# A change to a kernel

A Trainium2 kernel in raw Bass. Each change is traced through the code before it is run; then its result is given, and at the end why.

## The inputs

From the reference program:

~~~python
kernel_name = 'mk_gnn_preln_d4_gnn_r64_a3c9f1'
~~~

The reference program's inputs, by name, type and shape:

~~~text
x: float32 [100000, 16]
src: int32 [50000]
dst: int32 [50000]
edge_attr_2: float32 [50000, 2]
edge_type_8: int32 [50000]
edge_weight: float32 [50000]
L0_gnn_weight: float32 [4, 4, 16, 16]
L1_gnn_pre_w1: float32 [16, 256]
L1_gnn_pre_b1: float32 [256]
L1_gnn_pre_w2: float32 [256, 256]
L1_gnn_pre_b2: float32 [256]
L1_gnn_conv_w: float32 [256, 256]
L1_gnn_conv_b: float32 [256]
L1_gnn_post_w1: float32 [512, 256]
L1_gnn_post_b1: float32 [256]
L1_gnn_post_w2: float32 [256, 16]
L1_gnn_post_b2: float32 [16]
L2_gnn_W1: float32 [8, 16, 32]
L2_gnn_root1: float32 [16, 32]
L2_gnn_b1: float32 [32]
L2_gnn_W2: float32 [8, 32, 16]
L2_gnn_root2: float32 [32, 16]
L2_gnn_b2: float32 [16]
~~~

## The kernel

This version passes the check below. Parts that the changes do not touch are left out, as marked.

~~~python
from contextlib import ExitStack
import concourse.bass as bass
from concourse import mybir
P = 128
NODES, EDGES, F, F2, HID, RELS, BASIS, STEPS = 100000, 50000, 16, 32, 256, 8, 4, 4
NODE_PARTS = 125
NODE_COLS = NODES // NODE_PARTS
COLS = 392
SLOTS = COLS * P
GROUP, RING = 8, 7
BODY = GROUP * RING
TURNS = COLS // BODY
FULL_PARTS = EDGES // COLS
REST = EDGES - FULL_PARTS * COLS
REC = 8
LO_BITS = 9
LO, HI = 1 << LO_BITS, 256
PAD_KEY = 196 << LO_BITS
# ... lines 19 to 24 left out
fp32, fp16, bf16, i32 = mybir.dt.float32, mybir.dt.float16, mybir.dt.bfloat16, mybir.dt.int32
# ... lines 26 to 28 left out
class Chain:
    def __init__(self, eng, sem, turn=None, per_turn=0, before=0):
        self.eng, self.sem, self.n = eng, sem, before
        self.turn, self.per_turn = turn, per_turn
    def do(self, ins):
        ins.then_inc(self.sem, 1)
        self.n += 1
        return self
    def sync(self):
        base = 0 if self.turn is None else self.turn * self.per_turn
        self.eng.wait_ge(self.sem, base + self.n)
class Phase:
    spent = []
    MOST = 32
    def __init__(self, nc, name):
        self.nc, self.name, self.ctx, self.own = nc, name, ExitStack(), []
# ... lines 45 to 51 left out
    def sb(self, name, shape, dt=fp32):
        return self.ctx.enter_context(self.nc.sbuf_tensor(f"{self.name}_{name}", shape, dt))
    def ps(self, name, shape, dt=fp32):
        return self.ctx.enter_context(self.nc.psum_tensor(f"{self.name}_{name}", shape, dt))
    def sem(self, name):
        sem = self.ctx.enter_context(self.nc.semaphore(f"{self.name}_{name}"))
        self.own.append(sem.num)
        return sem
    def block(self):
        return self.ctx.enter_context(self.nc.Block())
# ... lines 62 to 66 left out
        def _(sp):
            first = 0
            for n in range(1, len(nums) + 1):
                if n == len(nums) or nums[n] != nums[n - 1] + 1:
                    sp.sem_clear(range(nums[first], nums[n - 1] + 1))
                    first = n
class PoolRing:
    def __init__(self, ctx, nc, name="all"):
        self.sems = [ctx.enter_context(nc.semaphore(f"pool_dma_{name}{g}")) for g in range(RING)]
        self.before = [0] * RING
    def done(self, eng, slot, count):
        eng.wait_ge(self.sems[slot], self.before[slot] + count)
    def end_phase(self, slots, count):
        for g in slots:
            self.before[g] += count
def node_rows(dram):
    return dram.rearrange("(p j) f -> p (j f)", p=NODE_PARTS)
def node_dma(eng, out, in_, sem):
    eng.dma_start(out[0:112], in_[0:112]).then_inc(sem, 16)
    eng.dma_start(out[112:NODE_PARTS], in_[112:NODE_PARTS]).then_inc(sem, 16)
def turns(eng, body, count=TURNS):
# ... lines 88 to 90 left out
class NormSteps:
    def __init__(self, ph, nc, s, piece, add_table, out_table):
        N = NODE_PARTS
        self.nc, self.s, self.piece = nc, s, piece
        self.src = add_table
        self.dst = node_rows(out_table)
# ... lines 97 to 102 left out
        self.landed, self.used, self.own, self.centred, self.squared, self.varied, self.rooted, self.done, self.stored, self.tick = (
            ph.sem("norm_" + n) for n in ("landed", "used", "own", "centred", "squared", "varied", "rooted", "done", "stored", "tick"))
# ... lines 105 to 108 left out
    def store(self, sp, i):
        w = self.piece * F
        sp.wait_ge(self.done, i + 1)
        node_dma(sp, self.dst[:, bass.ds(i * w, w)], self.h[:], self.stored)
    def dve(self, dve, i):
# ... lines 114 to 127 left out
        def total():
# ... lines 129 to 131 left out
            dve.sem_inc(self.tick, 1)
            nc.vector.tensor_reduce(self.mean[:], by_node(x), AX, ALU.add).then_inc(self.own, 1)
        def centre():
            dve.wait_ge(self.own, OWN * i + 2)
            wait(dve, self.done, i)
# ... lines 137 to 146 left out
        def finish():
            dve.wait_ge(self.own, OWN * i + 7)
            wait(dve, self.stored, 32 * i)
            nc.vector.scalar_tensor_tensor(out=by_node(self.h[:]), in0=by_node(self.cent[:]), scalar=0.0,
                                           in1=spread(self.inv[:]), op0=ALU.max, op1=ALU.mult).then_inc(self.done, 1)
# ... lines 152 to 161 left out
        nc = self.nc
        def square():
            act.wait_ge(self.centred, i + 1)
            wait(act, self.varied, i)
            nc.scalar.activation(self.square[:], self.cent[:], ACT.Square).then_inc(self.squared, 1)
        def root():
            act.wait_ge(self.varied, i + 1)
            nc.scalar.activation(self.root[:], self.var[:], ACT.Sqrt).then_inc(self.rooted, 1)
        return [square, root]
def wait(eng, sem, value):
    if not isinstance(value, int) or value > 0:
        eng.wait_ge(sem, value)
def setup_phase(nc, d, s):
    with Phase(nc, "su") as ph:
        keys = {n: ph.sb(n, [P, COLS], i32) for n in ("src", "dst", "typ")}
        wts = ph.sb("wts", [P, COLS])
        attr = ph.sb("attr", [P, COLS, 2])
# ... lines 179 to 193 stand in the diff
            nc.gpsimd.affine_select(out=tri[:], in_=tri[:], compare_op=ALU.is_gt, fill=0.0,
# ... lines 195 to 263 stand in the diff
            c.do(nc.vector.tensor_reduce(any_fall[:], falls[:], AX, ALU.max))
            c.sync()
            nc.vector.tensor_copy(any16[:], any_fall[:]).then_inc(found, 1)
            dve.wait_ge(counted, 1)
            c.do(nc.vector.tensor_copy(flag[:], total_ps[0:1, 0:1]))
            c.sync()
        @block.tensor
        def _(pe):
            pe.wait_ge(found, 1)
            nc.tensor.matmul(total_ps[:, 0:1], s["ones16"][:], any16[:], start=True, stop=True).then_inc(counted, 1)
def histogram_phase(nc, s, name, rec, scratch):
    with Phase(nc, name) as ph:
        ki = ph.sb("ki", [P, COLS], i32)
        digit = {"lo": ph.sb("lo", [P, COLS], i32), "hi": ph.sb("hi", [P, COLS], i32)}
        part = {n: ph.sb(n, [P, COLS], i32) for n in ("lo_a", "lo_b", "hi_a", "hi_b")}
        width = {"lo_a": 16, "lo_b": 32, "hi_a": 16, "hi_b": 16}
        hot = {n: ph.sb(n + "_hot", [P, BODY, w], fp16) for n, w in width.items()}
        zero16 = ph.sb("zero16", [P, 32], fp16)
        count_ps = {n: ph.ps(n + "_count", [16, 512]) for n in ("lo", "hi")}
        count = {"lo": ph.sb("count_lo", [16, 32]), "hi": ph.sb("count_hi", [16, 16])}
        flat = {"lo": ph.sb("flat_lo", [P, LO]), "hi": ph.sb("flat_hi", [P, HI])}
        start = ph.sb("start", [P, LO])
        start_i = ph.sb("start_i", [P, LO], i32)
        each_i = ph.sb("each_i", [P, LO], i32)
        over_i = ph.sb("over_i", [P, LO], i32)
        hot_built, hot_used, counted, flattened = ph.sem("hot_built"), ph.sem("hot_used"), ph.sem("counted"), ph.sem("flattened")
        own, taken, peown = ph.sem("own"), ph.sem("taken"), ph.sem("peown")
        split = {"lo": 32, "hi": 16}
        block = ph.block()
        @block.vector
        def _(dve):
            c = Chain(dve, own)
            c.do(nc.vector.tensor_copy(ki[:], rec[:, :, 0]))
            c.do(nc.vector.memset(zero16[:], 0.0))
            c.sync()
            c.do(nc.vector.tensor_scalar(digit["lo"][:], ki[:], LO - 1, None, ALU.bitwise_and))
# ... lines 300 to 303 left out
            c.do(nc.vector.tensor_scalar(part["lo_a"][:], digit["lo"][:], 5, None, ALU.logical_shift_right))
            c.do(nc.vector.tensor_scalar(part["lo_b"][:], digit["lo"][:], 31, None, ALU.bitwise_and))
            c.do(nc.vector.tensor_scalar(part["hi_a"][:], digit["hi"][:], 4, None, ALU.logical_shift_right))
            c.do(nc.vector.tensor_scalar(part["hi_b"][:], digit["hi"][:], 15, None, ALU.bitwise_and))
# ... lines 308 to 317 left out
            dve.wait_ge(counted, 1)
# ... lines 319 to 334 left out
        def _(pe):
# ... lines 336 to 351 left out
            last.then_inc(counted, 1)
        @block.sync
        def _(sp):
            sp.wait_ge(taken, 2)
            sp.dma_start(scratch["lo"].rearrange("(a b) -> a b", a=16), count["lo"][:]).then_inc(peown, 16)
            sp.dma_start(scratch["hi"].rearrange("(a b) -> a b", a=16), count["hi"][:]).then_inc(peown, 16)
            sp.wait_ge(peown, 32)
            sp.dma_start(flat["lo"][:], scratch["lo"].partition_broadcast(P)).then_inc(flattened, 16)
            sp.dma_start(flat["hi"][:], scratch["hi"].partition_broadcast(P)).then_inc(flattened, 16)
            sp.wait_ge(flattened, 32)
def zero_tables(sp, s, zeroed):
    n = 0
    for table in s["zero_tables"]:
        rows = node_rows(table)
        piece = 3200 if rows.shape[1] % 3200 == 0 else 3400
        for a in range(0, rows.shape[1], piece):
            node_dma(sp, rows[:, a:a + piece], s["zero"][0:NODE_PARTS, 0:piece], zeroed)
            n += 32
    for row in s["zero_rows"]:
# ... lines 371 to 376 stand in the diff
        hot = ph.sb("hot", [P, NO, buckets], fp16)
        away = ph.sb("away", [P, 2, buckets], fp16)
        seen = ph.sb("seen", [P, NO, buckets], fp16)
        junk = ph.sb("junk", [P, NJ, buckets])
        digit = ph.sb("digit", [P, COLS // SHARE])
        rank = ph.sb("rank", [P, RING, GROUP])
        rank_i = ph.sb("rank_i", [P, GROUP], i32)
        row_i = ph.sb("row_i", [P, GROUP], i32)
        col_i = ph.sb("col_i", [P, GROUP], i32)
        place = ph.sb("place", [P, RING, GROUP], i32)
        data = ph.sb("data", [P, RING, GROUP * REC])
        sums = ph.ps("sums", [P, NO, 512])
        hot_by_act, hot_by_dve, seen_added = ph.sem("hot_by_act"), ph.sem("hot_by_dve"), ph.sem("seen_added")
        summed, rank_read = ph.sem("summed"), ph.sem("rank_read")
        away_ok, made = ph.sem("away_ok"), ph.sem("made")
        placed, staged, turn_sem, own = ph.sem("placed"), ph.sem("staged"), ph.sem("turn"), ph.sem("own")
        ring = s["ring"]
# ... lines 394 to 398 left out
        block = ph.block()
        def wait_hot(eng, t, k):
            if k % SHARE == SHARE - 1:
                eng.wait_ge(hot_by_dve, t * (BODY // SHARE) + k // SHARE + 1)
            else:
                eng.wait_ge(hot_by_act, t * (BODY // SHARE * (SHARE - 1)) + k // SHARE * (SHARE - 1) + k % SHARE + 1)
        @block.vector
        def _(dve):
# ... lines 407 to 446 left out
            def index_steps(c, t, g, j, first_turn):
                def whole():
                    if not first_turn:
                        ring.done(dve, g, 16 * GROUP * t)
                    dve.wait_ge(rank_read, t * BODY + j + 1)
                    if first:
                        c.do(nc.vector.tensor_copy(rank_i[:], rank[:, g, :]))
                    else:
                        nc.vector.tensor_copy(place[:, g, :], rank[:, g, :]).then_inc(placed, 1)
# ... lines 456 to 466 left out
        def _(pe):
            def sum_columns(t, first_turn):
                for k in range(BODY):
# ... lines 470 to 474 left out
                    dst = sums[:, b, 0:buckets]
                    nc.tensor.matmul(dst, s["ones16"][:], seen[:, b, :], start=True, stop=False)
                    nc.tensor.matmul(dst, s["earlier16"][:], hot[:, b, :], start=False, stop=True).then_inc(summed, 1)
            turns(pe, sum_columns)
        @block.scalar
        def _(act):
# ... lines 481 to 484 left out
            def columns(t, first_turn):
# ... lines 486 to 494 left out
                for n, k in enumerate(mine):
# ... lines 496 to 498 left out
                    if k % GROUP == 0:
                        if not first_turn:
                            ring.done(act, g, 16 * GROUP * t)
                        nc.scalar.copy(data[:, g, :].rearrange("p (k w) -> p k w", w=REC),
                                       rec[:, bass.ds(t * BODY + g * GROUP, GROUP), :]).then_inc(staged, 1)
# ... lines 504 to 513 left out
            def _(sp):
                aside(sp)
        if norm:
            @block.sync
            def _(sp):
                norm.store(sp, 0)
                turns(sp, lambda t, first: norm.store(sp, t + 1))
                sp.wait_ge(norm.stored, 32 * (TURNS + 1))
        @block.gpsimd
        def _(pool):
            def move(t, first_turn):
                for g in range(RING):
                    pool.wait_ge(placed, RING * t + g + 1)
                    pool.sem_inc(turn_sem, 1)
                    pool.wait_ge(staged, RING * t + g + 1)
                    pool.sem_inc(turn_sem, 1)
                    for k in range(GROUP):
                        pool.indirect_dma_start(
                            out=out, out_offset=bass.IndirectOffsetOnAxis(ap=place[:, g, k:k + 1], axis=0),
                            in_=data[:, g, k * REC:(k + 1) * REC], in_offset=None).then_inc(ring.sems[g], 16)
# ... lines 534 to 537 left out
def reload_phase(nc, s, name, rec, table):
    with Phase(nc, name) as ph:
        loaded, own = ph.sem("loaded"), ph.sem("own")
        ki = ph.sb("ki", [P, COLS], i32)
        block = ph.block()
        @block.sync
        def _(sp):
            sp.dma_start(rec[:], table.rearrange("(p j) w -> p j w", j=COLS)).then_inc(loaded, 16)
        @block.vector
        def _(dve):
            dve.wait_ge(loaded, 16)
            c = Chain(dve, own)
            c.do(nc.vector.tensor_copy(ki[:], rec[:, :, 0]))
            c.sync()
            c.do(nc.vector.tensor_scalar(ki[:], ki[:], LO_BITS, None, ALU.logical_shift_right))
            c.sync()
            c.do(nc.vector.tensor_scalar(s["minus_hi"][:], ki[:], -1.0, None, ALU.mult))
            c.sync()
def enter_phase(nc):
    with Phase(nc, "enter") as ph:
        entered = ph.sem("entered")
        block = ph.block()
        @block.sync
        def _(sp):
            sp.sem_inc(entered, 1)
        @block.gpsimd
        def _(pool):
            pool.wait_ge(entered, 1)
        @block.scalar
        def _(act):
            act.wait_ge(entered, 1)
        @block.vector
        def _(dve):
            dve.wait_ge(entered, 1)
        @block.tensor
        def _(pe):
            pe.wait_ge(entered, 1)
def sort_records(nc, s, n, rec, scratch, halfway, out, aside=None, normed=None):
# ... lines 576 to 579 left out
def order_phase(nc, s, name, table, o, payload):
    with Phase(nc, name) as ph:
        rec = ph.sb("rec", [P, COLS, REC])
        before, after = ph.sb("before", [P, REC]), ph.sb("after", [P, REC])
        key = o["key"]
# ... lines 585 to 587 left out
        cleared, loaded, own, flags, turned = (ph.sem(n) for n in ("cleared", "loaded", "own", "flags", "turned"))
        block = ph.block()
        rows = table.rearrange("(p j) w -> p j w", j=COLS)
        @block.sync
        def _(sp):
            sp.dma_start(rec[:], rows).then_inc(loaded, 16)
            sp.wait_ge(cleared, 2)
            sp.dma_start(before[1:P, :], rows[0:P - 1, COLS - 1, :]).then_inc(loaded, 16)
            sp.dma_start(after[0:P - 1, :], rows[1:P, 0, :]).then_inc(loaded, 16)
        @block.vector
        def _(dve):
            nc.vector.memset(before[:], -1.0).then_inc(cleared, 1)
            nc.vector.memset(after[:], -1.0).then_inc(cleared, 1)
            dve.wait_ge(loaded, 48)
# ... lines 602 to 605 left out
            c.do(nc.vector.tensor_copy(o["other"][:], rec[:, :, 1]))
# ... lines 607 to 621 left out
            dve.sem_inc(flags, 1)
# ... lines 623 to 627 left out
        def _(pe):
            pe.wait_ge(flags, 1)
            nc.tensor.transpose(flag_ps[:, 0, :], flag[:, 0, :], s["ident"][:])
            nc.tensor.transpose(flag_ps[:, 1, :], flag[:, 1, :], s["ident"][:]).then_inc(turned, 1)
# ... lines 632 to 636 left out
        before = 0.0 if first else msgs[:, bass.ds(t * BODY - 1, 1), f]
        last = nc.vector.tensor_tensor_scan(msgs[:, cols, f], o["same"][:, cols], msgs[:, cols, f], before,
                                            ALU.mult, ALU.add)
    last.then_inc(own, 1)
def message_phase(nc, s, name, table, fin, o, wpad, weights, fout, msgs):
# ... lines 642 to 647 left out
    with Phase(nc, name) as ph:
        idx = ph.sb("idx", [P, RING, GROUP], i32)
        rows = ph.sb("rows", [P, RING, GROUP * fin])
# ... lines 651 to 655 left out
        bank_full, scaled, summed, tick = ph.sem("bank_full"), ph.sem("scaled"), ph.sem("summed"), ph.sem("tick")
        scanned, gather = ph.sem("scanned"), o["gather"]
        ring = s["ring"]
        block = ph.block()
        @block.gpsimd
        def _(pool):
            def fetch(t, first):
                for g in range(RING):
                    pool.wait_ge(staged, RING * t + g + 1)
                    pool.sem_inc(tick, 1)
                    if not first:
                        pool.wait_ge(turned, RING * (t - 1) + g + 1)
                        pool.sem_inc(tick, 1)
                    for k in range(GROUP):
                        pool.indirect_dma_start(
                            out=rows[:, g, k * fin:(k + 1) * fin], out_offset=None, in_=table,
                            in_offset=bass.IndirectOffsetOnAxis(ap=idx[:, g, k:k + 1], axis=0)).then_inc(ring.sems[g], 16)
# ... lines 673 to 728 left out
def carry_phase(nc, s, name, o, msgs, width):
    with Phase(nc, name) as ph:
# ... lines 731 to 735 left out
        own, scanned, turned, chained, back = (ph.sem(n) for n in ("own", "scanned", "turned", "chained", "back"))
        block = ph.block()
        w = width
        @block.vector
        def _(dve):
# ... lines 741 to 745 left out
            dve.sem_inc(scanned, 1)
# ... lines 747 to 751 left out
            dve.sem_inc(chained, 1)
# ... lines 753 to 760 left out
        def _(pe):
            pe.wait_ge(scanned, 1)
            nc.tensor.transpose(last_ps[0:w, 0:P], msgs[:, COLS - 1, 0:w], s["ident"][:]).then_inc(turned, 1)
            pe.wait_ge(chained, 1)
            nc.tensor.transpose(carry_ps[:, 0:w], carry_t[0:w, :], s["ident"][0:w, 0:w]).then_inc(back, 1)
def write_phase(nc, s, name, o, msgs, width, table, beside=None):
    with Phase(nc, name) as ph:
        idx = ph.sb("idx", [P, RING, GROUP], i32)
        data = ph.sb("data", [P, RING, GROUP * width])
        staged, tick = ph.sem("staged"), ph.sem("tick")
        ring = s["ring"]
        block = ph.block()
# ... lines 773 to 775 left out
        def _(act):
            def stage(t, first):
                for g in range(RING):
                    if not first:
                        ring.done(act, g, 16 * GROUP * t)
                    col = bass.ds(t * BODY + g * GROUP, GROUP)
                    nc.scalar.copy(idx[:, g, :], o["write"][:, col]).then_inc(staged, 1)
                    nc.scalar.copy(data[:, g, :].rearrange("p (k w) -> p k w", w=width), msgs[:, col, :]).then_inc(staged, 1)
            turns(act, stage)
        @block.gpsimd
        def _(pool):
            def put(t, first):
                for g in range(RING):
                    pool.wait_ge(staged, 2 * (RING * t + g + 1))
                    pool.sem_inc(tick, 1)
                    for k in range(GROUP):
                        pool.indirect_dma_start(
                            out=table, out_offset=bass.IndirectOffsetOnAxis(ap=idx[:, g, k:k + 1], axis=0),
                            in_=data[:, g, k * width:(k + 1) * width], in_offset=None,
                            bounds_check=NODES - 1, oob_is_err=False).then_inc(ring.sems[g], 16)
# ... lines 796 to 799 left out
def norm_phase(nc, s, name, add_table, out_table):
# ... lines 801 to 803 left out
    N = NODE_PARTS
    with Phase(nc, name) as ph:
        wa, wh = (F if t is None else t.shape[1] for t in (add_table, out_table))
        add = ph.sb("add", [N, 2, PIECE * wa])
# ... lines 808 to 811 left out
        own, centred, squared, varied, rooted, done = (ph.sem(n) for n in ("own", "centred", "squared", "varied", "rooted", "done"))
        landed = [ph.sem(f"landed{b}") for b in range(2)]
        stored = [ph.sem(f"stored{b}") for b in range(2)]
        used = ph.sem("used")
        block = ph.block()
        src = None if add_table is None else node_rows(add_table)
        dst = node_rows(out_table)
# ... lines 819 to 821 left out
        def _(sp):
            for i in range(NP):
                if src is not None:
                    if i >= 2:
                        sp.wait_ge(used, i - 1)
                    node_dma(sp, add[:, i % 2, :], src[:, i * PIECE * wa:(i + 1) * PIECE * wa], landed[i % 2])
        @block.vector
        def _(dve):
# ... lines 830 to 845 left out
            def scale(i):
# ... lines 847 to 861 left out
                if i >= 2:
                    dve.wait_ge(stored[i % 2], 32 * (i // 2))
# ... lines 864 to 866 left out
                nc.vector.scalar_tensor_tensor(out=res[:, :, 0:F], in0=by_node(cent[:, i % 2, :]), scalar=0.0,
                                               in1=spread(inv[:]), op0=ALU.max, op1=ALU.mult).then_inc(done, 1)
                dve.wait_ge(done, i + 1)
# ... lines 870 to 875 left out
        def _(act):
# ... lines 877 to 880 left out
            for i in range(NP):
# ... lines 882 to 885 left out
                act.wait_ge(done, i + 1)
                node_dma(act, dst[:, i * PIECE * wh:(i + 1) * PIECE * wh], h[:, i % 2, :], stored[i % 2])
            for b in range(2):
                act.wait_ge(stored[b], 32 * ((NP + 1 - b) // 2))
def basis_phase(nc, s, attr, basis, place):
    B = BASIS
    with Phase(nc, "hat") as ph:
# ... lines 893 to 897 left out
        own, set_, far, near = ph.sem("own"), ph.sem("set"), ph.sem("far"), ph.sem("near")
        block = ph.block()
        @block.vector
        def _(dve):
            dve.wait_ge(numbered, 1)
            nc.vector.tensor_copy(place, place_i[:])
            for u in range(B):
                nc.vector.memset(shift[:, u:u + 1], 1.0 - u * 2.0 / (B - 1)).then_inc(set_, 1)
            dve.wait_ge(near, 1)
            nc.vector.tensor_tensor(basis[:].rearrange("p e (u v) -> p e u v", v=B),
                                    hat[:, 0, :, :].unsqueeze(3).to_broadcast([P, COLS, B, B]),
                                    hat[:, 1, :, :].unsqueeze(2).to_broadcast([P, COLS, B, B]), ALU.mult).then_inc(own, 1)
            dve.wait_ge(own, 1)
        @block.gpsimd
        def _(pool):
            nc.gpsimd.iota(place_i[:], pattern=[[1, COLS]], base=1, channel_multiplier=COLS).then_inc(numbered, 1)
        @block.scalar
        def _(act):
            act.wait_ge(set_, B)
            for a in range(2):
                for u in range(B):
                    nc.scalar.activation(away[:, a, :, u], attr[:, :, a], ACT.Abs, bias=shift[:, u:u + 1]).then_inc(far, 1)
            act.wait_ge(far, 2 * B)
            nc.scalar.activation(hat[:], away[:], ACT.Relu, bias=s["ones"][:, 0:1], scale=-(B - 1) / 2.0).then_inc(near, 1)
def pad_phase(nc, name, tiles, places):
    with Phase(nc, name) as ph:
        zeroed, loaded = ph.sem("zeroed"), ph.sem("loaded")
        block = ph.block()
        @block.vector
        def _(dve):
            for tile in tiles:
                nc.vector.memset(tile, 0.0).then_inc(zeroed, 1)
        @block.sync
        def _(sp):
            sp.wait_ge(zeroed, len(tiles))
            for place, source in places:
                sp.dma_start(place, source).then_inc(loaded, 16)
            if places:
                sp.wait_ge(loaded, 16 * len(places))
def split_steps(nc, x, stack):
    part = lambda a, n: stack[:, :, a * F:(a + n) * F].rearrange("p c (n f) -> p c n f", f=F)
# ... lines 939 to 944 left out
class Split:
    def __init__(self, eng, own, done):
        self.eng, self.own, self.done = eng, own, done
    def start(self, steps, count):
        self.steps, self.count, self.n = steps, count, 0
    def step(self):
        last = len(self.steps) - 1
        wait(self.eng, self.own, last * self.count + self.n)
        ins = self.steps[self.n]()
        ins.then_inc(self.own if self.n < last else self.done, 1)
# ... lines 955 to 958 left out
def split_phase(nc, name, rows, width, loads, out, copies, ones=None):
    with Phase(nc, name) as ph:
        full = ph.sb("full", [rows, width])
        parts = ph.sb("parts", [rows, 3, width], bf16)
        loaded, own, split, laid = (ph.sem(n) for n in ("loaded", "own", "split", "laid"))
        block = ph.block()
        @block.sync
        def _(sp):
            for columns, source in loads:
                sp.dma_start(full[:, columns], source).then_inc(loaded, 16)
            sp.wait_ge(split, 1)
            for n in range(copies):
                sp.dma_start(out[rows * n:rows * (n + 1), :], parts[:, n % 3, :]).then_inc(laid, 16)
            sp.wait_ge(laid, 16 * copies)
        @block.vector
        def _(dve):
            if ones is not None:
                nc.vector.memset(ones, 1.0)
            dve.wait_ge(loaded, 16 * len(loads))
# ... lines 978 to 984 left out
            dve.sem_inc(split, 1)
def fold_phase(nc, s, d, w):
    H2 = HID // P
    with Phase(nc, "fold") as ph:
# ... lines 989 to 996 left out
        loaded, turned, copied, made, own = (ph.sem(n) for n in ("loaded", "turned", "copied", "made", "own"))
        block = ph.block()
# ... lines 999 to 1003 left out
        def _(sp):
            for tile, m in mats:
                sp.dma_start(tile, m.rearrange("(h p) o -> p h o", p=P)).then_inc(loaded, 16)
            for tile, v in vecs:
                for h in range(H2):
                    sp.dma_start(tile[:, h:h + 1], v[h * P:(h + 1) * P].rearrange("(p a) -> p a", a=1)).then_inc(loaded, 16)
            sp.wait_ge(loaded, 16 * (4 + 4 * H2))
# ... lines 1011 to 1031 left out
        def _(dve):
            dve.wait_ge(turned, 1)
            nc.vector.tensor_copy(pre_t[:], turn_ps[:]).then_inc(copied, 1)
            dve.wait_ge(made, 1)
            for m, n in enumerate(("msg", "self")):
                nc.vector.tensor_copy(w[n][:], prod_ps[n][:])
                nc.vector.tensor_tensor(w[n + "_b"][:], bias_ps[:, m * H2:(m + 1) * H2], bias[n][:], ALU.add)
def node_mlp_phase(nc, s, w, add_table, table, out, tiles, idx, edge_rows):
# ... lines 1040 to 1043 left out
    with Phase(nc, "nmlp") as ph:
        norm = NormSteps(ph, nc, s, R5 * NCHUNK, add_table, table)
        rows = norm.h[:].rearrange("p (k w) -> p k w", k=R5)
# ... lines 1047 to 1056 left out
        back, back_ok, tick = ph.sem("back"), ph.sem("back_ok"), ph.sem("tick")
        split, own = ph.sem("split"), ph.sem("own")
        idx_staged = ph.sem("idx_staged")
        ring = s["ring"]
        block = ph.block()
        dst = node_rows(out)
# ... lines 1063 to 1068 left out
        def _(sp):
            norm.load(sp, 0)
            norm.load(sp, 1)
            norm.store(sp, 0)
            def move(t):
                norm.load(sp, t + 1)
                norm.store(sp, t)
            with sp.Fori(1, NT - 1) as t:
                move(t)
            norm.store(sp, NT - 1)
            sp.wait_ge(norm.stored, 32 * NT)
# ... lines 1080 to 1262 left out
        made, out, landed, turned, own = (ph.sem(n) for n in ("made", "out", "landed", "turned", "own"))
        block = ph.block()
# ... lines 1265 to 1267 left out
            c.do(nc.vector.tensor_scalar(clamped[:], o["key"][:], float(NODES - 1), None, ALU.min))
# ... lines 1269 to 1277 left out
        def _(sp):
            sp.wait_ge(made, 1)
            for a, src in enumerate((o["other"], clamped, o["write"])):
                sp.dma_start(flats[a].rearrange("(p j) -> p j", j=COLS), src[:]).then_inc(out, 16)
            sp.dma_start(same_flat.rearrange("(p j) -> p j", j=COLS), same16[:]).then_inc(out, 16)
            sp.wait_ge(out, 64)
            for a in range(3):
                sp.dma_start(back[:, a, :, :], flats[a].rearrange("(b q p) -> q b p", q=Q, p=P)).then_inc(landed, 16)
            sp.wait_ge(landed, 48)
        @block.tensor
        def _(pe):
            pe.wait_ge(landed, 48)
            for a in range(3):
                for b in range(B):
                    last = nc.tensor.transpose(turned_ps[:, a, b * Q:(b + 1) * Q], back[:, a, b, :], s["ident"][0:Q, 0:Q])
            last.then_inc(turned, 1)
def edge_mlp_phase(nc, s, w, table, tiles, same_flat, out, idx, rows):
# ... lines 1295 to 1323 left out
    with Phase(nc, "emlp") as ph:
# ... lines 1325 to 1335 left out
        staged, tick, turned, rows_ok = ph.sem("staged"), ph.sem("tick"), ph.sem("turned"), ph.sem("rows_ok")
# ... lines 1337 to 1339 left out
        own = {n: ph.sem("own_" + n) for n in "mz"}
        ring = s["ring"]
        same_in = ph.sem("same_in")
        block = ph.block()
        side = {"m": 0, "z": 1}
        @block.sync
        def _(sp):
            def load(t, first):
                for b in range(2):
                    c = 2 * t + b
                    wait(sp, scanned, PIECES * c)
                    sp.dma_start(same[:], same_flat[bass.ds(c * E, E)].partition_broadcast(P)).then_inc(same_in, 16)
            turns(sp, load)
        @block.gpsimd
        def _(pool):
            def put(c, b):
                pool.wait_ge(back_ok, c + 1)
                pool.sem_inc(tick, 1)
                for k in range(CHUNK):
                    pool.indirect_dma_start(
                        out=out, out_offset=bass.IndirectOffsetOnAxis(ap=idx_out[:, b, k:k + 1], axis=0),
                        in_=res_rows[:, b, k * F:(k + 1) * F], in_offset=None,
                        bounds_check=NODES - 1, oob_is_err=False).then_inc(ring.sems[4 + b], 16)
            def fetch(kind, c, b):
                e = side[kind]
                pool.wait_ge(staged, c + 1)
                pool.sem_inc(tick, 1)
                if not isinstance(c, int) or c >= 2:
                    pool.wait_ge(split[kind], c - 1)
                    pool.sem_inc(tick, 1)
                for k in range(CHUNK):
                    pool.indirect_dma_start(
                        out=rows[:, b, e, k * F:(k + 1) * F], out_offset=None, in_=table,
                        in_offset=bass.IndirectOffsetOnAxis(ap=idx[:, b, e, k:k + 1], axis=0)).then_inc(ring.sems[2 * b + e], 16)
# ... lines 1374 to 1506 left out
        def _(dve):
# ... lines 1508 to 1587 left out
            dve.sem_inc(staged, 1)
# ... lines 1589 to 1598 left out
def count_beside(nc, s, o, kind, inverse, ph, block):
# ... lines 1600 to 1602 left out
    after = ph.sb("after", [P, COLS])
# ... lines 1604 to 1608 left out
    own, ready, turned, chained, back = (ph.sem("count_" + n) for n in ("own", "ready", "turned", "chained", "back"))
    @block.vector
    def _(dve):
# ... lines 1612 to 1616 left out
        c.do(nc.vector.tensor_scalar(in_last[:], o["key"][:], o["key"][:, COLS - 1:COLS], None, ALU.is_equal))
# ... lines 1618 to 1624 left out
        dve.sem_inc(ready, 1)
# ... lines 1626 to 1630 left out
        dve.sem_inc(chained, 1)
# ... lines 1632 to 1644 left out
        dve.sem_inc(ready, 1)
# ... lines 1646 to 1650 left out
        dve.sem_inc(chained, 1)
# ... lines 1652 to 1665 left out
    def _(pe):
        for n in range(2):
            pe.wait_ge(ready, n + 1)
            col = COLS - 1 if n == 0 else 0
            nc.tensor.transpose(edge_ps[:, 0:P], seen[:, col, :], s["ident"][:]).then_inc(turned, 1)
            pe.wait_ge(chained, n + 1)
            nc.tensor.transpose(carry_ps[:, 0:R], carry_t[:], s["ident"][0:R, 0:R]).then_inc(back, 1)
# ... lines 1673 to 1676 left out
        block = ph.block()
        @block.vector
        def _(dve):
            nc.vector.tensor_tensor(hot[:], s["iota"][:, 0:RELS].unsqueeze(1).to_broadcast([P, COLS, RELS]),
                                    kind[:].unsqueeze(2).to_broadcast([P, COLS, RELS]), ALU.is_equal).then_inc(hot_built, 1)
            dve.wait_ge(hot_built, 1)
            nc.vector.tensor_tensor(weights[:], hot[:], inverse[:].unsqueeze(2).to_broadcast([P, COLS, RELS]), ALU.mult)
def node_relation_phase(nc, s, w, table, agg, mid_table):
# ... lines 1685 to 1687 left out
    with Phase(nc, "nrel") as ph:
        rows = ph.sb("rows", [N, R5, W1])
# ... lines 1690 to 1698 left out
        mid_turned, mid_t_ok, out_made, out_ok, tick = (ph.sem(n) for n in ("mid_turned", "mid_t_ok", "out_made", "out_ok", "tick"))
        landed = [ph.sem(f"landed{k}") for k in range(R5)]
        ring = s["ring"]
        block = ph.block()
        src, agg_rows, dst = node_rows(table), node_rows(agg), node_rows(mid_table)
# ... lines 1704 to 1715 left out
        def _(sp):
            def load(t, first):
                for k in range(R5):
                    wait(sp, mid_sum, R5 * (t - 1) + k + 1)
                    node_dma(sp, rows[:, k, :], src[:, bass.ds((t * R5 + k) * W1, W1)], landed[k])
                    node_dma(sp, sums[:, k, :], agg_rows[:, bass.ds((t * R5 + k) * W2, W2)], landed[k])
            turns(sp, load, NT)
# ... lines 1723 to 1816 left out
        def _(pool):
            def store(t, first):
                for k in range(R5):
                    pool.wait_ge(mid_ok, R5 * t + k + 1)
                    pool.sem_inc(tick, 1)
                    pool.dma_start(dst[:, bass.ds((t * R5 + k) * W2, W2)], mid[:, k, :]).then_inc(ring.sems[k], 16)
            turns(pool, store, NT)
            for k in range(R5):
                ring.done(pool, k, 16 * NT)
    s["ring"].end_phase(range(5), 16 * (NODE_COLS // NCHUNK // 5))
def propagate_phase(nc, s, name, table, gather, weight, o, msgs, next_gather=None):
    width = F if next_gather is None else F + 1
    with Phase(nc, name) as ph:
        idx = ph.sb("idx", [P, RING, GROUP], i32)
        rows = ph.sb("rows", [P, RING, GROUP * width])
        staged, used, tick, scaled, scanned = (ph.sem(n) for n in ("staged", "used", "tick", "scaled", "scanned"))
        ring = s["ring"]
        block = ph.block()
        @block.gpsimd
        def _(pool):
            def fetch(t, first):
                for g in range(RING):
                    pool.wait_ge(staged, RING * t + g + 1)
                    pool.sem_inc(tick, 1)
                    if not first:
                        pool.wait_ge(used, RING * (t - 1) + g + 1)
                        pool.sem_inc(tick, 1)
                    for k in range(GROUP):
                        pool.indirect_dma_start(
                            out=rows[:, g, k * width:(k + 1) * width], out_offset=None, in_=table,
                            in_offset=bass.IndirectOffsetOnAxis(ap=idx[:, g, k:k + 1], axis=0)).then_inc(ring.sems[g], 16)
            turns(pool, fetch)
        @block.scalar
        def _(act):
            for g in range(RING):
                nc.scalar.copy(idx[:, g, :], gather[:, g * GROUP:(g + 1) * GROUP]).then_inc(staged, 1)
            def stage(t, first):
                for g in range(RING):
                    ring.done(act, g, 16 * GROUP * (t + 1))
                    nc.scalar.copy(idx[:, g, :], gather[:, bass.ds((t + 1) * BODY + g * GROUP, GROUP)]).then_inc(staged, 1)
            turns(act, stage)
# ... lines 1858 to 1872 left out
def keep_phase(nc, name, msgs, table):
    with Phase(nc, name) as ph:
        stored = ph.sem("stored")
        block = ph.block()
        @block.sync
        def _(sp):
            sp.dma_start(table[1:1 + SLOTS, :].rearrange("(p j) f -> p j f", j=COLS), msgs[:, :, 0:F]).then_inc(stored, 16)
            sp.wait_ge(stored, 16)
def finish_phase(nc, s, table, out):
    PARTS, N = 5, NODE_PARTS
    W = NODE_COLS * F // PARTS
    with Phase(nc, "fin") as ph:
        add = ph.sb("add", [N, PARTS, W])
        summed, stored = ph.sem("summed"), ph.sem("stored")
        landed = [ph.sem(f"landed{i}") for i in range(PARTS)]
        block = ph.block()
        src, dst = node_rows(table), node_rows(out)
        @block.sync
        def _(sp):
            for i in range(PARTS):
                node_dma(sp, add[:, i, :], src[:, i * W:(i + 1) * W], landed[i])
            for i in range(PARTS):
                sp.wait_ge(summed, i + 1)
                node_dma(sp, dst[:, i * W:(i + 1) * W], add[:, i, :], stored)
            sp.wait_ge(stored, 32 * PARTS)
        @block.vector
        def _(dve):
            for i in range(PARTS):
                dve.wait_ge(landed[i], 32)
                nc.vector.tensor_tensor(add[:, i, :], s["x"][0:N, i * W:(i + 1) * W], add[:, i, :], ALU.add).then_inc(summed, 1)
def graph_kernel(nc, d, out):
    ctx = ExitStack()
    internal = lambda name, shape, dt=fp32: nc.dram_tensor(name, shape, dt, kind="Internal").ap()
    tables = {n: internal("t_" + n, (NODES, w)) for n, w in
# ... lines 1907 to 1909 left out
    scratch = {"lo": internal("count_lo", (LO,)), "hi": internal("count_hi", (HI,))}
    sorted_once, sorted_src, sorted_dst = (internal(n, (SLOTS, REC)) for n in ("sorted_once", "sorted_src", "sorted_dst"))
    flats = [internal(f"flat{a}", (SLOTS,)) for a in range(3)]
    same_flat = internal("same_flat", (SLOTS,), bf16)
    with ctx:
        def sb(name, shape, dt=fp32, to=ctx):
            return to.enter_context(nc.sbuf_tensor(name, shape, dt))
        Phase.spent.clear()
        s = dict(ring=PoolRing(ctx, nc), ident=sb("ident", [P, P]), ident16=sb("ident16", [P, P], bf16), ones=sb("ones", [P, LO]), iota=sb("iota", [P, 32]), x=sb("x_nodes", [P, NODE_COLS * F]),
                 zero_tables=[tables[n] for n in ("agg0", "agg2", "agg3", "y4")], zero_rows=[t[0:1, :] for t in steps])
        s["place"] = sb("place", [P, NODE_COLS])
        orders = []
        for n in "ba":
            orders.append(dict(
                same=sb(n + "_same", [P, COLS]),
                first=sb(n + "_first", [P, COLS]), write=sb(n + "_write", [P, COLS]),
                gather=sb(n + "_gather", [P, COLS + BODY], i32), goes_on=sb(n + "_goes_on", [P, 1]),
                cross=sb(n + "_cross", [F2, P]), span=sb(n + "_span", [F2, P])))
        by_dst, by_src = orders
        weight = sb("weight", [P, COLS])
        kind, inverse = sb("kind", [P, COLS]), sb("inverse", [P, COLS])
        by_dst.update(key=sb("b_key", [P, COLS]), other=sb("b_other", [P, COLS]))
        early = ctx.enter_context(ExitStack())
        by_src.update(key=sb("a_key", [P, COLS], fp32, early), other=sb("a_other", [P, COLS], fp32, early))
        attr = sb("attr", [P, COLS, 2], fp32, early)
        with ExitStack() as part:
            t = lambda name, shape, dt=fp32: sb(name, shape, dt, part)
# ... lines 1937 to 1949 stand in the diff
                enter_phase(nc)
                sort_records(nc, dict(s, ring=PoolRing(ctx, nc, "general")), "b", s["rec_b"], scratch, sorted_once, sorted_dst)
        order_phase(nc, s, "order_a", sorted_src, by_src, [(weight[:], 2), (attr[:], (3, 5))])
        order_phase(nc, s, "order_b", sorted_dst, by_dst, [(kind[:], 2)])
        with ExitStack() as part:
            t = lambda name, shape, dt=fp32: sb(name, shape, dt, part)
            msgs = t("msgs0", [P, COLS, F + 1])
            half = part.enter_context(ExitStack())
            basis, wpad = sb("basis", [P, COLS, BASIS * BASIS], fp32, half), sb("wpad0", [P, 8, 256], fp32, half)
            basis_phase(nc, s, attr, basis, msgs[:, :, F])
            flat_w = d["L0_gnn_weight"].rearrange("u v i o -> i (u v) o")
            pad_phase(nc, "pad0", [wpad[:]],
                      [(wpad[F * q:F * (q + 1), q, :].rearrange("p (k o) -> p k o", o=F), flat_w) for q in range(8)])
            message_phase(nc, s, "msg0", tables["h0"], F, by_src, wpad, basis, F, msgs)
            half.close()
            carry_phase(nc, s, "scan0", by_src, msgs, F)
# ... lines 1966 to 1968 left out
        with ExitStack() as part:
            t = lambda name, shape, dt=fp32: sb(name, shape, dt, part)
# ... lines 1971 to 1975 left out
            for q in range(8):
                rows = slice(F * q, F * (q + 1))
                for h in range(2):
                    places.append((w["post_w2"][:, h, q, rows], d["L1_gnn_post_w2"][h * P:(h + 1) * P, :]))
                places.append((w["post_b2"][rows, :], d["L1_gnn_post_b2"].rearrange("(p a) -> p a", a=1)))
            pad_phase(nc, "pad1", [w["post_w2"][:]], places)
            split_phase(nc, "wsplit", F, HID, [(slice(0, HID), d["L1_gnn_pre_w1"])], w["stack"], 8)
            tiles = [t(f"tile_{a}", [P, COLS + BODY], i32) for a in ("src", "dst", "write")]
            tile_order_phase(nc, s, "tiles", by_dst, flats, same_flat, tiles)
            idx, edge_rows = t("edge_idx", [P, 2, 2, CHUNK], i32), t("edge_rows", [P, 2, 2, CHUNK * F])
# ... lines 1986 to 1988 left out
        with ExitStack() as part:
            t = lambda name, shape, dt=fp32: sb(name, shape, dt, part)
# ... lines 1991 to 2052 left out
~~~

## The check

Each version is built for the chip and then run in the instruction-level simulator with its race detector on. The run must end, and the outputs must be finite and agree with the reference within bounds. A version can fail by a data race, a semaphore race, a deadlock, NaN or inf, wrong values, a read of memory that it has not written, or a refusal by the build. The simulator fills memory that was never written with NaN and refuses most reads of bytes that still belong to an earlier tile. The race detector takes semaphore waits and drains, with what follows from them, as order. Queue order serves between TensorE's matmuls and transposes, except in the row-tile case below; on another engine it does not order a compute instruction's write after an earlier compute instruction's read, whatever the distance. It also counts as data races, when nothing orders them, two engines on one PSUM bank and 32-partition quadrant, reads included; two matmuls from different row tiles of one tiling mode into one bank and quadrant; and two Pool instructions in which different Q7 cores both read or both write the same 16 partitions, the cores being counted from each operand's start partition. A wait on an engine's compute instruction covers its earlier compute instructions. Most reads of SBUF or PSUM bytes last written under another tensor's name are refused, padding included.

## Change 1, to the kernel above

~~~diff
--- before.py
+++ after.py
@@ -179,15 +179,36 @@
         iota_i = ph.sb("iota_i", [P, LO], i32)
         row_i = ph.sb("row_i", [P, 1], i32)
         tri = ph.sb("tri", [P, P])
-        filled, loaded, masked = ph.sem("filled"), ph.sem("loaded"), ph.sem("masked")
+        filled, masked = ph.sem("filled"), ph.sem("masked")
+        loaded = {n: ph.sem("loaded_" + n) for n in ("src", "dst", "typ", "wts", "attr")}
         own, vown = ph.sem("own"), ph.sem("vown")
         block = ph.block()
+        full = FULL_PARTS * COLS
+        flat = {"src": (keys["src"], d["src"]), "dst": (keys["dst"], d["dst"]), "typ": (keys["typ"], d["edge_type_8"]),
+                "wts": (wts, d["edge_weight"])}
+        ea = d["edge_attr_2"]
+        def whole(eng, n):
+            tile, dram = flat[n]
+            eng.dma_start(tile[0:FULL_PARTS, :], dram[0:full].rearrange("(p j) -> p j", j=COLS)).then_inc(loaded[n], 16)
         @block.gpsimd
         def _(pool):
             nc.gpsimd.memset(s["ident"][:], 0.0).then_inc(own, 1)
             nc.gpsimd.memset(tri[:], 1.0).then_inc(own, 1)
             nc.gpsimd.iota(iota_i[:], pattern=[[1, LO]], base=0, channel_multiplier=0).then_inc(masked, 1)
             nc.gpsimd.iota(row_i[:], pattern=[[0, 1]], base=0, channel_multiplier=1).then_inc(masked, 1)
+            for m, n in enumerate(("dst", "src", "typ", "wts")):
+                tile, dram = flat[n]
+                pool.wait_ge(filled, m + 2)
+                pool.sem_inc(own, 1)
+                if m == 0:
+                    pool.dma_start(s["after"][FULL_PARTS - 1:FULL_PARTS, :],
+                                   d["dst"][full:full + 1].rearrange("(p j) -> p j", p=1)).then_inc(s["after_in"], 16)
+                pool.dma_start(tile[FULL_PARTS:FULL_PARTS + 1, 0:REST],
+                               dram[full:EDGES].rearrange("(p j) -> p j", p=1)).then_inc(loaded[n], 16)
+            pool.wait_ge(filled, 6)
+            pool.sem_inc(own, 1)
+            pool.dma_start(attr[FULL_PARTS:FULL_PARTS + 1, 0:REST, :],
+                           ea[full:EDGES, :].rearrange("(p j) w -> p j w", p=1)).then_inc(loaded["attr"], 16)
             pool.wait_ge(own, 2)
             nc.gpsimd.affine_select(out=s["ident"][:], in_=s["ident"][:], compare_op=ALU.not_equal, fill=1.0,
                                     base=0, pattern=[[-1, P]], channel_multiplier=1).then_inc(masked, 1)
@@ -195,69 +216,70 @@
                                     base=0, pattern=[[1, P]], channel_multiplier=-1).then_inc(masked, 1)
         @block.vector
         def _(dve):
+            nc.vector.memset(s["after"][:], PAD_KEY).then_inc(filled, 1)
+            nc.vector.memset(keys["dst"][:], PAD_KEY).then_inc(filled, 1)
             nc.vector.memset(keys["src"][:], PAD_KEY).then_inc(filled, 1)
-            nc.vector.memset(keys["dst"][:], PAD_KEY).then_inc(filled, 1)
             nc.vector.memset(keys["typ"][:], 0).then_inc(filled, 1)
             nc.vector.memset(wts[:], 0.0).then_inc(filled, 1)
             nc.vector.memset(attr[:], 0.0).then_inc(filled, 1)
             c = Chain(dve, vown)
-            c.do(nc.vector.memset(s["zero"][:], 0.0))
+            c.do(nc.vector.memset(s["rec_b"][:], 0.0))
             c.do(nc.vector.memset(s["rec_a"][:], 0.0))
-            c.do(nc.vector.memset(s["rec_b"][:], 0.0))
             c.do(nc.vector.memset(s["ones16"][:], 1.0))
             c.do(nc.vector.memset(s["ones"][:], 1.0))
+            c.sync()
+            dve.wait_ge(loaded["dst"], 32)
+            nc.vector.tensor_copy(s["rec_b"][:, :, 0], keys["dst"][:])
+            nc.vector.tensor_scalar(s["rec_a"][:, :, 1], keys["dst"][:], float(NODES - 1), None, ALU.min)
+            dve.wait_ge(loaded["src"], 32)
+            nc.vector.tensor_copy(s["rec_a"][:, :, 0], keys["src"][:])
+            nc.vector.tensor_scalar(s["rec_b"][:, :, 1], keys["src"][:], float(NODES - 1), None, ALU.min)
+            dve.wait_ge(loaded["typ"], 32)
+            nc.vector.tensor_copy(s["rec_b"][:, :, 2], keys["typ"][:])
+            dve.wait_ge(loaded["wts"], 32)
+            nc.vector.tensor_copy(s["rec_a"][:, :, 2], wts[:])
+            dve.wait_ge(loaded["attr"], 32)
+            nc.vector.tensor_copy(s["rec_a"][:, :, 3:5], attr[:])
             dve.wait_ge(masked, 4)
             nc.vector.tensor_copy(s["row"][:], row_i[:])
             nc.vector.tensor_copy(s["ident16"][:], s["ident"][:])
             nc.vector.tensor_copy(s["iota"][:], iota_i[:, 0:32])
             nc.vector.tensor_copy(s["iota16"][:], iota_i[:])
             nc.vector.tensor_copy(s["earlier16"][:], tri[:])
-            dve.wait_ge(loaded, 16 * 12)
-            c.sync()
-            for rec, key, other in (("rec_a", "src", "dst"), ("rec_b", "dst", "src")):
-                nc.vector.tensor_copy(s[rec][:, :, 0], keys[key][:])
-                nc.vector.tensor_scalar(s[rec][:, :, 1], keys[other][:], float(NODES - 1), None, ALU.min)
-            nc.vector.tensor_copy(s["rec_a"][:, :, 2], wts[:])
-            nc.vector.tensor_copy(s["rec_a"][:, :, 3:5], attr[:])
-            nc.vector.tensor_copy(s["rec_b"][:, :, 2], keys["typ"][:])
+            nc.vector.memset(s["zero"][:], 0.0)
+        @block.scalar
+        def _(act):
+            act.wait_ge(filled, 6)
+            whole(act, "wts")
+            act.dma_start(attr[0:FULL_PARTS, :, :], ea[0:full, :].rearrange("(p j) w -> p j w", j=COLS)).then_inc(loaded["attr"], 16)
         @block.sync
         def _(sp):
-            sp.wait_ge(filled, 5)
-            full = FULL_PARTS * COLS
-            for tile, dram in ((keys["src"], d["src"]), (keys["dst"], d["dst"]), (keys["typ"], d["edge_type_8"]),
-                               (wts, d["edge_weight"])):
-                sp.dma_start(tile[0:FULL_PARTS, :], dram[0:full].rearrange("(p j) -> p j", j=COLS)).then_inc(loaded, 16)
-                sp.dma_start(tile[FULL_PARTS:FULL_PARTS + 1, 0:REST],
-                             dram[full:EDGES].rearrange("(p j) -> p j", p=1)).then_inc(loaded, 16)
-            ea = d["edge_attr_2"]
-            sp.dma_start(attr[0:FULL_PARTS, :, :], ea[0:full, :].rearrange("(p j) w -> p j w", j=COLS)).then_inc(loaded, 16)
-            sp.dma_start(attr[FULL_PARTS:FULL_PARTS + 1, 0:REST, :],
-                         ea[full:EDGES, :].rearrange("(p j) w -> p j w", p=1)).then_inc(loaded, 16)
-            x_rows = node_rows(d["x"])
-            node_dma(sp, s["x"][0:NODE_PARTS, :], x_rows, loaded)
-            sp.wait_ge(loaded, 16 * 12)
+            sp.wait_ge(filled, 1)
+            sp.dma_start(s["after"][0:FULL_PARTS - 1, :],
+                         d["dst"][COLS:full].rearrange("(p j) -> p j", j=COLS)[:, 0:1]).then_inc(s["after_in"], 16)
+            for m, n in enumerate(("dst", "src", "typ")):
+                sp.wait_ge(filled, m + 2)
+                whole(sp, n)
+            node_dma(sp, s["x"][0:NODE_PARTS, :], node_rows(d["x"]), s["x_in"])
 def descent_phase(nc, s, flag, sorted_dst):
     with Phase(nc, "desc") as ph:
-        after = ph.sb("after", [P, REC])
         falls = ph.sb("falls", [P, COLS])
         any_fall = ph.sb("any_fall", [P, 1])
         any16 = ph.sb("any16", [P, 1], fp16)
+        after = ph.sb("after", [P, 1])
         total_ps = ph.ps("total_ps", [P, 8])
-        padded, loaded, stored, own, found, counted = (ph.sem(n) for n in ("padded", "loaded", "stored", "own", "found", "counted"))
+        own, found, counted = (ph.sem(n) for n in ("own", "found", "counted"))
         block = ph.block()
         key = s["rec_b"][:, :, 0]
         @block.sync
         def _(sp):
-            rows = sorted_dst.rearrange("(p j) w -> p j w", j=COLS)
-            sp.dma_start(rows, s["rec_b"][:]).then_inc(stored, 16)
-            sp.wait_ge(stored, 16)
-            sp.wait_ge(padded, 1)
-            sp.dma_start(after[0:P - 1, :], rows[1:P, 0, :]).then_inc(loaded, 16)
+            sp.dma_start(sorted_dst.rearrange("(p j) w -> p j w", j=COLS), s["rec_b"][:]).then_inc(s["dst_out"], 16)
         @block.vector
         def _(dve):
-            nc.vector.memset(after[:], PAD_KEY).then_inc(padded, 1)
-            dve.wait_ge(loaded, 16)
             c = Chain(dve, own)
+            dve.wait_ge(s["after_in"], 32)
+            c.do(nc.vector.tensor_copy(after[:], s["after"][:]))
+            c.sync()
             c.do(nc.vector.tensor_tensor(falls[:, 0:COLS - 1], key[:, 0:COLS - 1], key[:, 1:COLS], ALU.is_gt))
             c.do(nc.vector.tensor_tensor(falls[:, COLS - 1:COLS], key[:, COLS - 1:COLS], after[:, 0:1], ALU.is_gt))
             c.sync()
@@ -371,6 +393,8 @@
         sp.dma_start(row, s["zero"][0:1, 0:row.shape[1]]).then_inc(zeroed, 16)
         n += 16
     sp.wait_ge(zeroed, n)
+    sp.wait_ge(s["dst_out"], 16)
+    sp.wait_ge(s["x_in"], 32)
 def sort_pass(nc, s, name, rec, minus_digit, base, buckets, out, first, aside=None, normed=None):
     NO, SHARE, NJ = 8, 4, 4
     with Phase(nc, name) as ph:
@@ -1937,13 +1961,15 @@
             s.update(zero=t("zero", [P, 3400]), iota16=t("iota16", [P, LO], fp16), earlier16=t("earlier16", [P, P], fp16), ones16=t("ones16", [P, P], fp16),
                      rec_a=t("rec_a", [P, COLS, REC]), rec_b=t("rec_b", [P, COLS, REC]), minus_lo=t("minus_lo", [P, COLS]),
                      minus_hi=t("minus_hi", [P, COLS]), row=t("row", [P, 1]),
-                     base_lo=t("base_lo", [P, LO], fp16), base_hi=t("base_hi", [P, HI], fp16))
+                     base_lo=t("base_lo", [P, LO], fp16), base_hi=t("base_hi", [P, HI], fp16), after=t("after", [P, 1], i32),
+                     x_in=part.enter_context(nc.semaphore("x_in")), dst_out=part.enter_context(nc.semaphore("dst_out")),
+                     after_in=part.enter_context(nc.semaphore("after_in")))
             setup_phase(nc, d, s)
             flag = t("flag", [1, 1], i32)
             descent_phase(nc, s, flag, sorted_dst)
             zeroed = part.enter_context(nc.semaphore("zeroed"))
             sort_records(nc, s, "a", s["rec_a"], scratch, sorted_once, sorted_src, lambda sp: zero_tables(sp, s, zeroed), tables["h0"])
-            Phase.spent.append(zeroed.num)
+            Phase.spent += [zeroed.num, s["x_in"].num, s["dst_out"].num, s["after_in"].num]
             recycle(nc)
             unsorted = nc.values_load(flag[0:1, 0:1])
             with nc.If(unsorted != 0):
~~~

### Trace

1. The diff in order.
   - `setup_phase` semaphores: `loaded` becomes five (`src`, `dst`, `typ`, `wts`, `attr`). A helper `whole` loads rows 0..126.
   - Pool block: after two memsets and two iotas it gains waits on `filled`, five `pool.sem_inc(own, 1)` and six DMAs for the last row. The old `pool.wait_ge(own, 2)` stays below them.
   - Vector block: the memset of `s["after"]` comes first, `dst` before `src`. Records are filled per semaphore, and `s["zero"]` is set last.
   - New Scalar block loads `wts` and `attr`. Sync loads the `after` column, three keys and x.
   - `descent_phase`: the `after` column comes from `s["after"]`, and the store of `rec_b` is no longer waited for there.
   - `zero_tables` gains waits on `dst_out` and `x_in`.
   - `graph_kernel`: three semaphores and one `[P, 1]` i32 tile, and the spent list grows.

2. Shapes. `FULL_PARTS` = 50000 // 392 = 127, `full` = 49784, `REST` = 216. Row 127 takes 216 elements from `dram[49784:50000]`. `d["dst"][392:49784]` holds 49392 = 126 × 392 elements, so `[:, 0:1]` is `[126, 1]` and fits `s["after"][0:126]`. Partition 126 gets `dst[49784]`, the first key of row 127. Partition 127 keeps `PAD_KEY`, and the last key of row 127 is padding of the same value, so `is_gt` is false there. The values are right.

3. `filled`. Vector raises it to 1 (`after`), 2 (`dst`), 3 (`src`), 4 (`typ`), 5 (`wts`), 6 (`attr`). Sync waits 1, then 2, 3, 4. Pool waits `m + 2`: 2 `dst`, 3 `src`, 4 `typ`, 5 `wts`, then 6. Scalar waits 6. Each DMA into one of these six tiles follows the memset of its tile. Pool's piece of `after` is issued after 2, which also covers 1.

4. Does each `loaded` semaphore mean both pieces? Each receives 16 from the full-row DMA and 16 from the Pool DMA, and Vector waits for 32, the total. The Trainium skill's DMA page warns that partial counts say nothing when DMAs share a semaphore; here only the full sum is awaited. `after_in` is 16 + 16 with a wait for 32. `x_in` gets 32 from `node_dma`, `dst_out` gets 16. The counts agree.

5. A cycle? Vector reaches its `loaded` waits after all six `filled` increments, which depend on nothing. Pool's DMAs need only `filled`, and Vector's `masked` wait of 4 needs Pool to pass those waits. No engine waits on something behind itself, so no deadlock.

6. Record columns. The `rec_b` and `rec_a` memsets are covered by `c.sync()` at `vown` 4, placed before the first column copy. The copies write disjoint columns. `s["rec_a"][:, :, 1]` and `s["rec_b"][:, :, 0]` read `keys["dst"]` after 32; the `src` pair likewise. `s["zero"]` is written last and read only in a later phase, as other uncounted copies at the end of this block are.

7. The delayed stores. `sorted_dst` is filled from `rec_b` while sorting of `rec_a` goes on. Vector only reads `rec_b` in the descent. The wait on `dst_out` stands in `zero_tables`, run as the aside of sort "a", before the conditional sort "b" can write either. The x rows are waited there too. Which pass of sort "a" has the aside and which the norm is in left-out lines (576 to 579); the printed sync blocks suit different passes. Nothing printed contradicts the order.

8. Pool's `own`. Before the change, only the two memsets raised it: `nc.gpsimd.memset(s["ident"][:], 0.0).then_inc(own, 1)` and the same for `tri`. So `pool.wait_ge(own, 2)` meant both were complete. Now four loop trips and the one for `attr` each run `pool.sem_inc(own, 1)` before that wait. Increments that can stand before it: 2 from engine instructions and 5 from `sem_inc`, total 7, while the threshold is still 2. Can the wait be met without the memsets?

9. The Trainium skill's PSUM page says that a sequencer instruction, a semaphore op among them, waits only for earlier instructions to be dispatched, not completed, so a trailing increment is no completion signal. With `filled` at 2 and 3, the trips m = 0 and m = 1 bring `own` to 2 by themselves, and `filled` depends on Vector alone. By m = 3 there are four such increments. Nothing between the memsets and the wait requires the memsets to be complete, so the threshold can be met by the wrong increments.

10. What depends on it: `affine_select` with `in_=s["ident"][:]` and `in_=tri[:]` reads and rewrites what the memsets wrote. The memsets have a long head start, so the bytes would probably be right in a run. Pool's five `sem_inc` meet the wait without the memsets, so it does not order the two `affine_select` after them. Elsewhere the printed Pool blocks put such carriers on separate semaphores, `turn_sem` and `tick`, whose values no printed wait reads. If the detector took Pool's `sem_inc` as following its engine instructions, value 2 would mean the two memsets, and this would close.

11. A second place: these Pool DMAs raise semaphores shared with Sync or Scalar, and `recycle` later clears them. Every other printed Pool DMA raises a `ring.sems` entry that is carried across phases. The Trainium skill does not say that mixing is refused; all increments are awaited before the phase ends, or before the spent list is cleared in the case of `after_in`.

12. Operands: the Pool DMAs neither cast nor transpose, since keys, types and `after` are i32 and `wts` and `attr` fp32. The `tensor_copy` from `s["after"]` to the fp32 `desc_after` is an ordinary cast in SBUF. The new tile adds 4 bytes per partition.

13. Weighing: values, counts and data order close. The place left open is `pool.wait_ge(own, 2)` with seven possible increments ahead of it. The forecast is a semaphore race reported on `own`; the remaining doubt is whether Pool's `sem_inc` is counted in order behind the memsets.

Verdict before the run: it fails with a semaphore race (chance of passing: 36 in 100).

### Result

The version was refused by the build.

~~~text
ValueError: Your last dimension for in_dst ap.ap=[[392, 126]] isn't contiguous! This results in O(n) DMAs for 1 element each. Fix or silence with `dma_start(..., allow_slow_non_contiguous=True)` or `with nc.allow_non_contiguous_dma(reason=...)`, which add [1, 1] padding
  line 2076, in kernel: graph_kernel(nc, d, out)
  line 1967, in graph_kernel: setup_phase(nc, d, s)
  line 255, in setup_phase: @block.sync
  line 258, in _: sp.dma_start(s["after"][0:FULL_PARTS - 1, :],
~~~

## Why change 1 failed

Another version passed the same check. Against the failing version (the hunks that bear on the fault; 2 others are left out):

~~~diff
--- before.py
+++ after.py
@@ -181,7 +181,9 @@
         tri = ph.sb("tri", [P, P])
         filled, masked = ph.sem("filled"), ph.sem("masked")
         loaded = {n: ph.sem("loaded_" + n) for n in ("src", "dst", "typ", "wts", "attr")}
-        own, vown = ph.sem("own"), ph.sem("vown")
+        ring = s["ring"]
+        rest = {n: g for g, n in enumerate(("after", "src", "dst", "typ", "wts", "attr"))}
+        own, vown, tick = ph.sem("own"), ph.sem("vown"), ph.sem("tick")
         block = ph.block()
         full = FULL_PARTS * COLS
         flat = {"src": (keys["src"], d["src"]), "dst": (keys["dst"], d["dst"]), "typ": (keys["typ"], d["edge_type_8"]),
@@ -199,16 +201,16 @@
             for m, n in enumerate(("dst", "src", "typ", "wts")):
                 tile, dram = flat[n]
                 pool.wait_ge(filled, m + 2)
-                pool.sem_inc(own, 1)
+                pool.sem_inc(tick, 1)
                 if m == 0:
                     pool.dma_start(s["after"][FULL_PARTS - 1:FULL_PARTS, :],
-                                   d["dst"][full:full + 1].rearrange("(p j) -> p j", p=1)).then_inc(s["after_in"], 16)
+                                   d["dst"][full:full + 2].rearrange("(p j) -> p j", p=1)).then_inc(ring.sems[rest["after"]], 16)
                 pool.dma_start(tile[FULL_PARTS:FULL_PARTS + 1, 0:REST],
-                               dram[full:EDGES].rearrange("(p j) -> p j", p=1)).then_inc(loaded[n], 16)
+                               dram[full:EDGES].rearrange("(p j) -> p j", p=1)).then_inc(ring.sems[rest[n]], 16)
             pool.wait_ge(filled, 6)
-            pool.sem_inc(own, 1)
+            pool.sem_inc(tick, 1)
             pool.dma_start(attr[FULL_PARTS:FULL_PARTS + 1, 0:REST, :],
-                           ea[full:EDGES, :].rearrange("(p j) w -> p j w", p=1)).then_inc(loaded["attr"], 16)
+                           ea[full:EDGES, :].rearrange("(p j) w -> p j w", p=1)).then_inc(ring.sems[rest["attr"]], 16)
             pool.wait_ge(own, 2)
             nc.gpsimd.affine_select(out=s["ident"][:], in_=s["ident"][:], compare_op=ALU.not_equal, fill=1.0,
                                     base=0, pattern=[[-1, P]], channel_multiplier=1).then_inc(masked, 1)
@@ -256,11 +264,12 @@
         def _(sp):
             sp.wait_ge(filled, 1)
             sp.dma_start(s["after"][0:FULL_PARTS - 1, :],
-                         d["dst"][COLS:full].rearrange("(p j) -> p j", j=COLS)[:, 0:1]).then_inc(s["after_in"], 16)
+                         d["dst"][COLS:full].rearrange("(p j) -> p j", j=COLS)[:, 0:2]).then_inc(s["after_in"], 16)
             for m, n in enumerate(("dst", "src", "typ")):
                 sp.wait_ge(filled, m + 2)
                 whole(sp, n)
             node_dma(sp, s["x"][0:NODE_PARTS, :], node_rows(d["x"]), s["x_in"])
+    s["ring"].end_phase(range(6), 16)
 def descent_phase(nc, s, flag, sorted_dst):
     with Phase(nc, "desc") as ph:
         falls = ph.sb("falls", [P, COLS])
@@ -277,8 +286,8 @@
         @block.vector
         def _(dve):
             c = Chain(dve, own)
-            dve.wait_ge(s["after_in"], 32)
-            c.do(nc.vector.tensor_copy(after[:], s["after"][:]))
+            dve.wait_ge(s["after_in"], 16)
+            c.do(nc.vector.tensor_copy(after[:], s["after"][:, 0:1]))
             c.sync()
             c.do(nc.vector.tensor_tensor(falls[:, 0:COLS - 1], key[:, 0:COLS - 1], key[:, 1:COLS], ALU.is_gt))
             c.do(nc.vector.tensor_tensor(falls[:, COLS - 1:COLS], key[:, COLS - 1:COLS], after[:, 0:1], ALU.is_gt))
@@ -1961,7 +1970,7 @@
             s.update(zero=t("zero", [P, 3400]), iota16=t("iota16", [P, LO], fp16), earlier16=t("earlier16", [P, P], fp16), ones16=t("ones16", [P, P], fp16),
                      rec_a=t("rec_a", [P, COLS, REC]), rec_b=t("rec_b", [P, COLS, REC]), minus_lo=t("minus_lo", [P, COLS]),
                      minus_hi=t("minus_hi", [P, COLS]), row=t("row", [P, 1]),
-                     base_lo=t("base_lo", [P, LO], fp16), base_hi=t("base_hi", [P, HI], fp16), after=t("after", [P, 1], i32),
+                     base_lo=t("base_lo", [P, LO], fp16), base_hi=t("base_hi", [P, HI], fp16), after=t("after", [P, 2], i32),
                      x_in=part.enter_context(nc.semaphore("x_in")), dst_out=part.enter_context(nc.semaphore("dst_out")),
                      after_in=part.enter_context(nc.semaphore("after_in")))
             setup_phase(nc, d, s)
~~~

The builder refuses the Sync DMA that fills `s["after"][0:FULL_PARTS - 1, :]` from `d["dst"][COLS:full].rearrange("(p j) -> p j", j=COLS)[:, 0:1]`. `d["dst"]` is one-dimensional. Taking one element of each row of 392 leaves 126 elements that lie 392 apart: (49784 − 392) / 392 = 126. The message prints exactly that pattern, `ap.ap=[[392, 126]]`: the size-1 dimension is gone, so the last dimension is the strided one, and each element would need a DMA of its own. The rule is the builder's and comes from the message. The Trainium skill's DMA page supports the reason: a non-contiguous last dimension lowers to one descriptor per element.

The passing version reads `[:, 0:2]` into an `after` tile of `[P, 2]`, so by the same arithmetic a contiguous pair remains innermost under the row step. The descent then uses only `s["after"][:, 0:1]`. The Pool piece becomes `d["dst"][full:full + 2]` to fill the same two columns. This meets the rule with a real contiguous run of two elements; the `allow_slow_non_contiguous` switch that the message offers is not used. There are still 126 short runs.

On a chip. The build refuses this version, so no program exists and nothing reaches a chip.

The trace in hindsight. Step 2 stopped short; its shape and values are true. It computed `[126, 1]` for `d["dst"][392:49784]` with `[:, 0:1]` and closed on "fits `s["after"][0:126]`", checking shape and values but not the source's stride. Step 12 checked cast, transpose and dtype for the Pool DMAs alone among the DMAs, and never asked whether the last dimension is contiguous. The printed slice has step 392 between its elements, and the DMA page's row on a strided last dimension would have raised the question; the exact refusal is known from the message.

The forecast rested on steps 8 to 10: `pool.wait_ge(own, 2)` with five `sem_inc(own, 1)` ahead of it. Step 13 was false in taking that wait for the one place left open: the Sync DMA's source pattern was open too, and it is what stopped the build. The passing version moves these to `tick`, so `own` again counts only the two memsets. It also moves the Pool DMAs of step 11 from the `loaded` semaphores and `after_in` to `ring.sems`. Whether either would have failed was not run, because the build stopped first. The passing version has neither.

To carry over. When a change adds a DMA that takes one column of a row-major DRAM view, write out its step and count after size-1 dimensions drop. If the last remaining step is greater than 1, this builder refuses it in a raw Bass kernel unless slow access is allowed explicitly.
